# A change to a kernel

A Trainium2 kernel in raw Bass. Each change is traced through the code before it is run; then its result is given, and at the end why.

## The inputs

From the reference program:

~~~python
kernel_name = 'mk_adj_resnorm_d4_adj_r2_69b877'
~~~

The reference program's inputs, by name, type and shape:

~~~text
x: float32 [16, 512, 128]
adj: float32 [16, 512, 512]
L0_gnn_W: float32 [7, 144, 128]
L0_gnn_W_edges: float32 [7, 16]
L0_gnn_b: float32 [512, 128]
L1_gnn_bn1_gamma: float32 [128]
L1_gnn_bn1_beta: float32 [128]
L1_gnn_bn1_mean: float32 [128]
L1_gnn_bn1_var: float32 [128]
L1_gnn_w1: float32 [128, 128]
L1_gnn_b1: float32 [128]
L1_gnn_bn2_gamma: float32 [128]
L1_gnn_bn2_beta: float32 [128]
L1_gnn_bn2_mean: float32 [128]
L1_gnn_bn2_var: float32 [128]
L1_gnn_w2: float32 [128, 128]
L1_gnn_b2: float32 [128]
L1_gnn_w_skip: float32 [128, 128]
L1_gnn_b_skip: float32 [128]
L2_gnn_eps: float32 [1]
L2_gnn_W1: float32 [128, 256]
L2_gnn_b1: float32 [256]
L2_gnn_W2: float32 [256, 128]
L2_gnn_b2: float32 [128]
L3_gnn_w_se: float32 [3, 128]
L3_gnn_b_se: float32 [3]
L3_gnn_conv1_w: float32 [128, 128, 1]
L3_gnn_bn1_g: float32 [128]
L3_gnn_bn1_b: float32 [128]
L3_gnn_bn1_m: float32 [128]
L3_gnn_bn1_v: float32 [128]
L3_gnn_conv2_w: float32 [128, 128, 17]
L3_gnn_bn2_g: float32 [128]
L3_gnn_bn2_b: float32 [128]
L3_gnn_bn2_m: float32 [128]
L3_gnn_bn2_v: float32 [128]
L3_gnn_w_msg: float32 [128, 128]
L3_gnn_b_msg: float32 [128]
L3_gnn_w_ih: float32 [384, 256]
L3_gnn_b_ih: float32 [384]
L3_gnn_w_hh: float32 [384, 128]
L3_gnn_b_hh: float32 [384]
~~~

## The kernel

This version passes the check below. Parts that the changes do not touch are left out, as marked.

~~~python
from contextlib import ExitStack
import numpy as np
import concourse.bass as bass
from concourse import mybir
F32 = mybir.dt.float32
F16 = mybir.dt.float16
BF16 = mybir.dt.bfloat16
I32 = mybir.dt.int32
ALU = mybir.AluOpType
ACT = mybir.ActivationFunctionType
AX_X = mybir.AxisListType.X
P = 128
B, N, C = 16, 512, 128
T = N // P
# ... lines 15 to 17 left out
HALF = N // 2
HPAD = HALF + PAD
SX = 16.0
SW = 256.0
SE = 1024.0
DOWN = 1.0 / SW
# ... lines 24 to 29 left out
WCOLS = {}
# ... lines 31 to 38 left out
NRAW = WCOLS["tap_sums"][0]
# ... lines 40 to 48 left out
def row_masks():
    m = np.zeros((P, NM), np.float32)
    for t in range(T):
        for first, count, mask, less in ((ROW_AT, 4, MASK_ROW, LESS_ROW), (COL_AT, 4, MASK_COL, LESS_COL),
                                         (ONE_AT, 2, MASK_ONE, LESS_ONE)):
            for j in range(count):
                m[QUAD * t + first + j, mask] = SW
# ... lines 56 to 59 left out
def adj_resnorm(nc, x, xT, adj, adjT, weights, edge_w, edge_f, bias_rows, vecs, gin_b2, rel_b, ident, masks,
                bn_eps, out):
    ctx = ExitStack()
    with ctx:
        def sb(name, shape, dt=F32):
# ... lines 65 to 71 stand in the diff
        at_keep = sb("at_keep", [P, T, N])
        setup_view = at_keep[:].rearrange("p t n -> p (t n)")
        rows_f = setup_view[:, 0:NREL * C]
        rows_b = setup_view[:, NREL * C:NREL * C + 3 * C]
# ... lines 76 to 108 left out
        at_hi, at_lo = sb("at_hi", [P, T, N], F16), sb("at_lo", [P, T, N], F16)
        bt_hi, bt_lo = sb("bt_hi", [P, T, N], F16), sb("bt_lo", [P, T, N], F16)
        edge_w_sb = bt_hi[0:REL].rearrange("p t n -> p (t n)").bitcast(F32)[:, 0:NREL * C]\
            .rearrange("p (r c) -> p r c", r=NREL)
        tap_sums = bt_lo[:].rearrange("p t n -> p (t n)").bitcast(F32)
        x_hi, x_lo = sb("x_hi", [P, T, C], F16), sb("x_lo", [P, T, C], F16)
# ... lines 115 to 117 left out
        sum_rows = sb("sum_rows", [P, P], F16)
        sum_rows_b = sb("sum_rows_b", [P, P], F16)
        x_bias = sb("x_bias", [P, T, C])
        ax_hi, ax_lo = sb("ax_hi", [P, N], F16), sb("ax_lo", [P, N], F16)
        atx_hi, atx_lo = sb("atx_hi", [P, N], F16), sb("atx_lo", [P, N], F16)
        y1, y2, y3 = (sb(f"y{k}", [P, T, C]) for k in (1, 2, 3))
        rel_max, gcn2_out, x2_bias = y1, y2, y3
        x1 = sb("x1", [P, T, C])
# ... lines 126 to 134 left out
        x1_skip = sb("x1_skip", [P, T, C])
        p2_hi, p2_lo = sb("p2_hi", [P, N], F16), sb("p2_lo", [P, N], F16)
        x2 = sb("x2", [P, T, C])
        x2_hi, x2_lo = sb("x2_hi", [P, T, C], F16), sb("x2_lo", [P, T, C], F16)
# ... lines 139 to 144 left out
        x3T_hi, x3T_lo = sb("x3T_hi", [P, N], F16), sb("x3T_lo", [P, N], F16)
# ... lines 146 to 152 left out
        expd = shared[:, 0:2 * N].rearrange("p (t n) -> p t n", t=2)
        kern = shared[:, 2 * N:6 * N].rearrange("p (t n) -> p t n", t=T)
        hid = expd
        at = 6 * N
        h1 = shared[:, at:at + 3 * HALF].rearrange("p (e u) -> p e u", e=3)
# ... lines 158 to 164 stand in the diff
        half_var = [sb(f"half_var{k}", [P, T]) for k in range(4)]
        newton = [sb(f"newton{k}", [P, T]) for k in range(4)]
        newton_t = [sb(f"newton_t{k}", [P, T]) for k in range(4)]
        minus_mean = [sb(f"minus_mean{k}", [P, T]) for k in range(4)]
# ... lines 169 to 180 left out
        pa = ctx.enter_context(nc.psum_tensor("pa", [P, 4, N], F32))
        pb = ctx.enter_context(nc.psum_tensor("pb", [P, 2, N], F32))
# ... lines 183 to 206 left out
        rel_read = [sem(f"rel_read{t}") for t in range(T)]
# ... lines 208 to 218 left out
        dve_step = sem("dve_step")
        pool_step = sem("pool_step")
        def W(name, lo=0, width=None):
            a, b = WCOLS[name]
            b = b if width is None else a + lo + width
            return w_hi[:, a + lo:b], w_lo[:, a + lo:b]
        class Counts:
            def __init__(self, eng, i):
                if isinstance(i, int):
                    at = {k: i + k for k in range(-3, 3)}
                    self.has_in, self.has_a, self.has_b, self.has_c, self.has_d = (
                        0 <= g < B for g in (i + 1, i, i - 1, i - 2, i - 3))
                    self.again_in, self.again_a, self.again_b, self.again_c, self.again_d = (
                        g > 0 for g in (i + 1, i, i - 1, i - 2, i - 3))
                else:
                    at = {k: eng.snap(i + k) for k in range(-3, 3)}
                    for value in at.values():
# ... lines 236 to 241 stand in the diff
            if prologue is not None:
                prologue()
            for i in range(4):
                iteration(i)
# ... lines 246 to 251 left out
        def _(sp):
# ... lines 253 to 266 left out
            def iteration(i):
                c = Counts(sp, i)
                if c.has_in:
                    g = i + 1
                    sp.wait_ge(s["a_lo_done"], c.prev_in)
                    sp.dma_start(a_in[:], adj[g].rearrange("(t p) m -> p t m", p=P)).then_inc(s["a_loaded"], 16)
                    sp.wait_ge(s["x_lo_done"], c.prev_in)
# ... lines 274 to 279 left out
                if c.has_b:
                    if c.again_b:
                        sp.wait_ge(kern_done[T - 1], c.prev_b)
                    else:
                        sp.wait_ge(s["ranks_done"], 3)
# ... lines 285 to 292 left out
        def _(pool):
# ... lines 294 to 308 left out
            def step(ins):
                steps[0] += 1
                return ins.then_inc(pool_step, 1)
# ... lines 312 to 336 left out
            def iteration(i):
                c = Counts(pool, i)
                if c.has_b:
                    if c.again_b:
                        pool.wait_ge(s["x3_done"], c.prev_b)
                    pool.wait_ge(s["bt_done"], c.n_b)
# ... lines 343 to 345 left out
                    nc.gpsimd.tensor_tensor(diag_sum[:], diag_sum[:], diagonal[:].unsqueeze(1).to_broadcast([P, T, P]),
                                            ALU.add).then_inc(s["diag_sum_done"], 1)
                if c.has_c:
                    pool.wait_ge(s["h1_done"], c.n_c)
                    nc.gpsimd.tensor_tensor(h1[:, 2], h1[:, 0], h1[:, 1], ALU.add).then_inc(s["h1_sum_done"], 1)
# ... lines 351 to 353 left out
                if c.has_b:
                    pool.wait_ge(s["gcn2_done"], c.n_b)
                    nc.gpsimd.tensor_tensor(y2[:], gcn2_out[:], x1_skip[:], ALU.add).then_inc(s["y2_done"], 1)
                    pool.wait_ge(s["diag_hi_done"], c.n_b)
                    for k in range(2):
                        ins = lo_part(diag_lo[k], diag_sum[:, 2 * k:2 * k + 2], diag_hi[k])
                    ins.then_inc(s["diag_done"], 1)
# ... lines 361 to 363 left out
                if c.has_b:
                    pool.wait_ge(seed_done[1], c.n_b)
# ... lines 366 to 369 left out
                if c.has_a:
                    pool.wait_ge(seed_done[0], c.n_a)
                    newton_steps(0, SX).then_inc(norm_done[0], 1)
                if c.has_c:
                    for t in range(2, T):
                        pool.wait_ge(kern_hi_done[t], c.n_c)
                        ins = lo_part(kern_lo[:, t], kern[:, t], kern_hi[:, t])
                    ins.then_inc(s["kern_lo_done"], 1)
                    pool.wait_ge(s["msg_hi_done"], c.n_c)
                    lo_part(msg_lo[:], msg, msg_hi[:]).then_inc(s["msg_lo_done"], 1)
                if c.has_b:
                    pool.wait_ge(s["x2_done"], c.n_b)
                    nc.gpsimd.tensor_tensor(x2_bias[:], x2[:], gin_b2_sb[:].unsqueeze(1).to_broadcast([P, T, C]),
                                            ALU.add).then_inc(s["x2_bias_done"], 1)
                if c.has_in:
                    pool.wait_ge(s["y1_done"], c.prev_in)
                    pool.wait_ge(s["x_hi_done"], c.n_in)
                    nc.gpsimd.tensor_tensor(x_bias[:], x_in[:], rel_b_sb[:], ALU.add).then_inc(s["x_bias_done"], 1)
# ... lines 388 to 393 left out
                if c.has_a:
                    pool.wait_ge(s["g1_hi_done"], c.n_a)
                    lo_part(g1_lo[:], g1, g1_hi[:]).then_inc(s["g1_lo_done"], 1)
                if c.has_b:
                    pool.wait_ge(seed_done[2], c.n_b)
# ... lines 399 to 403 left out
            def prologue():
                pool.wait_ge(s["x_hi_done"], 1)
                nc.gpsimd.tensor_tensor(x_bias[:], x_in[:], rel_b_sb[:], ALU.add).then_inc(s["x_bias_done"], 1)
# ... lines 407 to 410 left out
                nc.gpsimd.tensor_tensor(tap_sums.rearrange("p (j c) -> p j c", c=C), taps[:, :, 1], taps[:, :, 0],
                                        ALU.add).then_inc(s["tap_sums_done"], 1)
            run(iteration, pool, prologue)
        @block.scalar
        def _(act):
            def weights_hi_rest():
# ... lines 417 to 419 left out
                nc.scalar.activation(w_hi[:, NRAW:], tap_sums, ACT.Copy, scale=SW).then_inc(s["w_hi_done"], 1)
            def hi_from(dst, src, scale=DOWN):
                return nc.scalar.activation(dst, src, ACT.Copy, scale=scale)
            def adjacency(src, hi, way, node_tiles):
                for t in node_tiles:
                    ins = nc.scalar.activation(hi[:, t], src[:, t], ACT.Copy, scale=SW,
                                               accum_out=sums[:, 2 * t + way:2 * t + way + 1])
                return ins
            def normalize(k, src, dst):
                for t in range(T):
                    ins = nc.scalar.activation(dst[:, t], src[:, t], ACT.Identity, scale=rstd[k][:, t:t + 1],
# ... lines 431 to 438 left out
            def kernel_hi(t, c):
                act.wait_ge(kern_done[t], c.n_c)
                hi_from(kern_hi[:, t], kern[:, t], 1.0).then_inc(kern_hi_done[t], 1)
            def iteration(i):
                c = Counts(act, i)
                loaded = 16 * c.n_in if isinstance(i, int) else act.snap(i * 16 + 32)
                loaded_x = 32 * c.n_in if isinstance(i, int) else act.snap(i * 32 + 64)
                if c.has_a:
                    act.wait_ge(s["ax_psum"], c.n_a)
                    hi_from(ax_hi[:], pa[:, 0]).then_inc(s["ax_hi_done"], 1)
                if c.has_c:
                    act.wait_ge(s["x3T_psum"], c.n_c)
                    hi_from(x3T_hi[:], pb[:, 0], 1.0).then_inc(s["x3T_hi_done"], 1)
# ... lines 452 to 459 stand in the diff
                    act.wait_ge(s["conv1_psum"], c.n_c)
                    nc.scalar.activation(h1[:, 0:2].rearrange("p e u -> p u e"),
                                         pc[:, 0].rearrange("p (u e) -> p u e", e=2), ACT.Relu,
                                         scale=conv1_scale[:], bias=conv1_shift[:]).then_inc(s["h1_done"], 1)
                if c.has_in:
# ... lines 465 to 467 left out
                if c.has_b:
                    act.wait_ge(s["p2_psum"], c.n_b)
                    hi_from(p2_hi[:], pb[:, 0]).then_inc(s["p2_hi_done"], 1)
                    act.wait_ge(s["diag_sum_done"], c.n_b)
                    for k in range(2):
                        ins = hi_from(diag_hi[k], diag_sum[:, 2 * k:2 * k + 2], 1.0)
                    ins.then_inc(s["diag_hi_done"], 1)
                if c.has_c:
                    act.wait_ge(s["h1_sum_done"], c.n_c)
                    hi_from(h1_hi[:, :, PAD // 2:PAD // 2 + HALF], h1, 1.0).then_inc(s["h1_hi_done"], 1)
                if c.has_in:
                    adjacency(a_in, a_hi, 0, range(2, T)).then_inc(s["a_hi_done"], 1)
                if c.has_c:
                    act.wait_ge(s["featT_psum"], c.n_c)
                    hi_from(left_rows[:], pc[:, 0].bitcast(BF16)[0:KD, 0:N], 1.0).then_inc(s["left_done"], 1)
                if c.has_b:
                    act.wait_ge(s["gcn2_psum"], c.n_b)
                    nc.scalar.activation(relu_part[:], tiles(pb[:, 1]), ACT.Relu, scale=(1.0 - LRELU) * DOWN)\
                        .then_inc(s["relu2_done"], 1)
                if c.has_in:
                    act.wait_ge(s["x_loaded"], loaded_x)
                    hi_from(x_hi[:], x_in[:], SX).then_inc(s["x_hi_done"], 1)
                if c.has_c:
                    distance_exp(0, c)
                    distance_exp(1, c)
                    kernel_hi(0, c)
                if c.has_a and not c.again_a:
                    weights_hi_rest()
# ... lines 496 to 501 stand in the diff
                    distance_exp(3, c)
                    act.wait_ge(s["msg_psum"], c.n_c)
                    nc.scalar.activation(msg, tiles(pc[:, 0]), ACT.Relu, scale=DOWN).then_inc(s["msg_done"], 1)
                if c.has_b:
                    act.wait_ge(norm_done[1], c.n_b)
                    normalize(1, y2, x2).then_inc(s["x2_done"], 1)
                    act.wait_ge(s["x2_done"], c.n_b)
                    hi_from(x2_hi[:], x2[:], 1.0).then_inc(s["x2_hi_done"], 1)
                if c.has_c:
                    kernel_hi(2, c)
                    act.wait_ge(s["msg_done"], c.n_c)
                    hi_from(msg_hi[:], msg, 1.0).then_inc(s["msg_hi_done"], 1)
                if c.has_a:
                    act.wait_ge(norm_done[0], c.n_a)
                    normalize(0, y1, x1).then_inc(s["x1_done"], 1)
                    act.wait_ge(s["x1_done"], c.n_a)
                    hi_from(x1_hi[:], x1[:], 1.0).then_inc(s["x1_hi_done"], 1)
                if c.has_c:
                    kernel_hi(3, c)
                    if c.again_c:
                        act.wait_ge(s["y4_done"], c.prev_c)
                    hi_from(x3_true[:], x3T[:], 1.0 / SX).then_inc(s["x3_true_done"], 1)
                if c.has_c:
                    act.wait_ge(s["conv_sum_done"], c.n_c)
# ... lines 526 to 528 left out
                    hi_from(xc_hi[:], xc, 1.0).then_inc(s["xc_hi_done"], 1)
                if c.has_b:
                    act.wait_ge(s["agg_psum"], c.n_b)
                    hi_from(agg_hi[:], pb[:, 0]).then_inc(s["agg_hi_done"], 1)
                if c.has_a:
                    act.wait_ge(s["p1_psum"], c.n_a)
                    hi_from(p1_hi[:], pa[:, 2]).then_inc(s["p1_hi_done"], 1)
                if c.has_in:
                    act.wait_ge(s["bt_done"], c.prev_in)
                    act.wait_ge(s["at_loaded"], loaded)
                    adjacency(at_in, at_hi, 1, range(0, 2)).then_inc(at_hi_done[0], 1)
                if c.has_b:
                    for k in range(2):
                        act.wait_ge(hid_psum[k], c.n_b)
                        nc.scalar.activation(hid[:, k], pb[:, 1 - k], ACT.Relu, scale=DOWN, bias=gin_b1[:, k:k + 1])\
                            .then_inc(hid_done[k], 1)
                    for k in range(2):
                        act.wait_ge(hid_done[k], c.n_b)
                        ins = hi_from(hid_hi[:, k], hid[:, k], 1.0)
                    ins.then_inc(hid_hi_done, 1)
                if c.has_in and not c.has_b:
                    adjacency(at_in, at_hi, 1, range(2, T)).then_inc(at_hi_done[1], 1)
                if c.has_a:
                    for k in range(2):
                        bank = pa[:, k].rearrange("p (t h c) -> p t h c", t=2, h=2)
                        act.wait_ge(gcn1_psum[k], c.n_a)
                        nc.scalar.activation(relu_part[:, 2 * k:2 * k + 2], bank[:, :, 0], ACT.Relu,
                                             scale=(1.0 - LRELU) * DOWN).then_inc(relu1_done[k], 1)
                if c.has_in and c.has_b:
                    adjacency(at_in, at_hi, 1, range(2, T)).then_inc(at_hi_done[1], 1)
                if c.has_a:
                    act.wait_ge(s["g1_done"], c.n_a)
                    hi_from(g1_hi[:], g1, 1.0).then_inc(s["g1_hi_done"], 1)
                if c.has_c:
                    act.wait_ge(s["nmp_psum"], c.n_c)
                    hi_from(nmp_hi[:], pc[:, 0], 1.0 / SE).then_inc(s["nmp_hi_done"], 1)
# ... lines 565 to 570 left out
                if c.has_d:
# ... lines 572 to 574 left out
                    normalize(3, tiles(pa[:, 3]), result).then_inc(s["result_done"], 1)
# ... lines 576 to 579 left out
                if c.has_b:
                    act.wait_ge(norm_done[2], c.n_b)
# ... lines 582 to 586 left out
            def prologue():
                act.wait_ge(s["at_loaded"], 16)
                for k in range(2):
                    adjacency(at_in, at_hi, 1, range(2 * k, 2 * k + 2)).then_inc(at_hi_done[k], 1)
                act.wait_ge(s["x_loaded"], 2 * 16)
                hi_from(x_hi[:], x_in[:], SX).then_inc(s["x_hi_done"], 1)
                hi_from(xT_hi[:], xT_in[:], SX).then_inc(s["xT_hi_done"], 1)
# ... lines 594 to 596 left out
                nc.scalar.activation(w_hi[:, 0:NFRONT], w_raw[:, 0:NFRONT], ACT.Copy, scale=SW)\
                    .then_inc(s["w_hi_done"], 1)
            run(iteration, act, prologue)
        @block.vector
        def _(dve):
            v = nc.vector
            steps = [0]
            def step(ins):
                steps[0] += 1
                ins.then_inc(dve_step, 1)
                return steps[0]
# ... lines 608 to 668 left out
            def prepare_weights():
# ... lines 670 to 679 left out
                dve.wait_ge(s["w_hi_done"], 1)
# ... lines 681 to 683 left out
                v.tensor_copy(bn_tmp[:, 1:2], bn_shift[:, 0:1]).then_inc(s["ranks_done"], 1)
            def gcn_rows():
                dve.wait_ge(s["biases_loaded"], 3 * 16)
                step(v.tensor_scalar(gin_b2_sb[:], gin_b2_sb[:], SX, None, ALU.mult))
                step(v.tensor_scalar(rows_b[:], bias_sb[:, 0:3 * C], mask(MASK_ONE), None, ALU.mult))
                dve.wait_ge(dve_step, steps[0])
                step(v.scalar_tensor_tensor(out=rows_f[:, 0:3 * C], in0=pb[:, 0, 0:3 * C], scalar=mask(MASK_ROW),
                                            in1=rows_b[:], op0=ALU.mult, op1=ALU.add))
                round_rows(3 * C)
                place(rank_all[:, 0:3 * C], slice(0, 3 * C), LESS_BOTH)
                to_own_partitions(rank_gcn, 3 * C)
                step(v.tensor_scalar(bn_tmp[:, 3:4], vec[:, VEC_EPS:VEC_EPS + 1], SW, SW, ALU.mult, ALU.add))
                dve.wait_ge(dve_step, steps[0])
                step(v.tensor_scalar(diagonal[:], ident_f[:], bn_tmp[:, 3:4], None, ALU.mult))
                dve.wait_ge(dve_step, steps[0])
                v.tensor_copy(bn_tmp[:, 0:1], bn_shift[:, 0:1]).then_inc(s["ranks_done"], 1)
            def layer3_biases():
                step(v.tensor_scalar(rows_f[:, 0:C + 4], bias_sb[:, BCOLS["msg"][0]:BCOLS["se"][1]], SW, None, ALU.mult))
                round_rows(C + 4)
# ... lines 703 to 714 stand in the diff
            def lo_from(dst, src, hi, scale=DOWN):
                return v.scalar_tensor_tensor(out=dst, in0=src, scalar=scale, in1=hi, op0=ALU.mult,
                                              op1=ALU.subtract)
            def norm_stats(k, src, src_scale):
# ... lines 719 to 724 left out
                halved = step(v.tensor_scalar(half_var[k][:], mean_var[k][:, :, 1], LN_EPS * src_scale * src_scale,
                                              0.5, ALU.add, ALU.mult))
# ... lines 727 to 730 left out
            def x_lo_part(n):
                dve.wait_ge(s["x_hi_done"], n)
                lo_from(x_lo[:], x_in[:], x_hi[:], SX).then_inc(s["x_lo_done"], 1)
            def xT_lo_part(n):
                dve.wait_ge(s["xT_hi_done"], n)
                lo_from(xT_lo[:], xT_in[:], xT_hi[:], SX).then_inc(s["xT_lo_done"], 1)
            def adjacency_lo(n):
                dve.wait_ge(s["a_hi_done"], n)
                lo_from(a_lo[:], a_in[:], a_hi[:], SW).then_inc(s["a_lo_done"], 1)
            def adjacencyT_lo(k, n):
                half = slice(2 * k, 2 * k + 2)
                dve.wait_ge(at_hi_done[k], n)
                ins = lo_from(at_lo[:, half], at_in[:, half], at_hi[:, half], SW)
                if k == 0:
                    step(ins)
                else:
                    ins.then_inc(s["at_lo_done"], 1)
# ... lines 748 to 755 left out
            def prologue():
                adjacencyT_lo(0, 1)
                adjacencyT_lo(1, 1)
                x_lo_part(1)
                relation_rows()
                xT_lo_part(1)
                adjacency_lo(1)
# ... lines 763 to 766 left out
                dve.wait_ge(dve_step, steps[0])
                v.sem_clear(dve_step)
                steps[0] = 0
# ... lines 770 to 775 stand in the diff
                    dve.wait_ge(rel_psum[t], c.n_a)
                    v.tensor_reduce(rel_max[:, t], seven.rearrange("p (r c) -> p c r", r=NREL), AX_X, ALU.max)\
                        .then_inc(rel_read[t], 1)
                def kernel_tile(t):
                    dve.wait_ge(exp_done[t], c.n_c)
                    if t == 0:
# ... lines 782 to 793 stand in the diff
                    v.tensor_scalar(feat[:, :, 0:3], pf[:, :, 0:3], 2.0 / (SX * SW), None, ALU.mult)\
                        .then_inc(s["feat_read"], 1)
                    dve.wait_ge(s["feat_read"], c.n_c)
# ... lines 797 to 799 left out
                    step(v.tensor_reduce(feat[:, :, 3], feat_sq[:], AX_X, ALU.add))
# ... lines 801 to 803 left out
                    step(v.tensor_tensor(feat_rest[:], feat[:], feat_parts[:, :, 0], ALU.subtract))
# ... lines 805 to 807 left out
                    step(v.tensor_tensor(feat_parts[:, :, 2], feat_rest[:], feat_parts[:, :, 1], ALU.subtract))
# ... lines 809 to 812 left out
                    left = feat_cols[:, :, 0:KD].rearrange("p t (a b d) -> p t a b d", a=3, b=3)
                    for a in range(3):
                        ins = v.tensor_scalar(left[:, :, a, :, 0:3],
# ... lines 816 to 826 stand in the diff
                if c.has_a:
                    relation_max(0)
                if c.has_c:
# ... lines 830 to 832 left out
                if c.has_a:
                    relation_max(1)
                if c.has_b:
                    dve.wait_ge(s["relu2_done"], c.n_b)
                    v.scalar_tensor_tensor(out=gcn2_out[:], in0=tiles(pb[:, 1]), scalar=LRELU * DOWN,
                                           in1=relu_part[:], op0=ALU.mult, op1=ALU.add).then_inc(s["gcn2_done"], 1)
# ... lines 839 to 842 left out
                if c.has_b:
                    dve.wait_ge(s["y2_done"], c.n_b)
                    norm_stats(1, y2, SX).then_inc(seed_done[1], 1)
                if c.has_a:
                    relation_max(3)
                if c.has_c:
                    kernel_tile(1)
                if c.has_a:
                    dve.wait_ge(s["x_bias_done"], c.n_a)
                    dve.wait_ge(rel_read[T - 1], c.n_a)
                    v.scalar_tensor_tensor(out=y1[:], in0=rel_max[:], scalar=1.0 / (SX * SW), in1=x_bias[:],
# ... lines 854 to 867 stand in the diff
                    x3_parity = x3T[:].rearrange("p (u e) -> p e u", e=2)
                    dve.wait_ge(s["conv2_psum"], c.n_c)
                    even_first = step(v.scalar_tensor_tensor(out=conv_sum[:, 0], in0=even_psum, scalar=conv2_scale[:],
                                                             in1=x3_parity[:, 0], op0=ALU.mult, op1=ALU.add))
                    step(v.scalar_tensor_tensor(out=conv_sum[:, 1], in0=sum_psum, scalar=conv2_scale[:],
                                                in1=x3_parity[:, 1], op0=ALU.mult, op1=ALU.add))
                    dve.wait_ge(dve_step, steps[0])
                    step(v.scalar_tensor_tensor(out=conv_sum[:, 1], in0=even_psum, scalar=conv2_minus[:],
                                                in1=conv_sum[:, 1], op0=ALU.mult, op1=ALU.add))
                if c.has_in and c.has_c:
                    x_lo_part(c.n_in)
                    xT_lo_part(c.n_in)
                if c.has_c:
                    dve.wait_ge(s["conv2_odd_psum"], c.n_c)
                    dve.wait_ge(dve_step, even_first)
                    step(v.scalar_tensor_tensor(out=conv_sum[:, 0], in0=odd_psum[:, 0:HALF], scalar=conv2_scale[:],
                                                in1=conv_sum[:, 0], op0=ALU.mult, op1=ALU.add))
                    dve.wait_ge(dve_step, steps[0] - 1)
                    v.scalar_tensor_tensor(out=conv_sum[:, 1], in0=odd_psum[:, 1:HALF + 1], scalar=conv2_minus[:],
                                           in1=conv_sum[:, 1], op0=ALU.mult, op1=ALU.add)\
                        .then_inc(s["conv_sum_done"], 1)
# ... lines 889 to 910 stand in the diff
                    adjacencyT_lo(0, c.n_in)
                if c.has_in and not c.has_b:
                    adjacencyT_lo(1, c.n_in)
                if c.has_d:
                    dve.wait_ge(s["y4T_psum"], c.n_d)
                    norm_stats(3, tiles(pa[:, 3]), 2.0).then_inc(seed_done[3], 1)
                if c.has_b:
                    dve.wait_ge(hid_hi_done, c.n_b)
                    for k in range(2):
                        ins = v.tensor_tensor(hid_lo[:, k], hid[:, k], hid_hi[:, k], ALU.subtract)
                    ins.then_inc(s["hid_lo_done"], 1)
                if c.has_a:
                    for k in range(2):
                        bank = pa[:, k].rearrange("p (t h c) -> p t h c", t=2, h=2)
                        pair = slice(2 * k, 2 * k + 2)
                        dve.wait_ge(relu1_done[k], c.n_a)
# ... lines 927 to 932 stand in the diff
                    hi_cols = sums_hi()
                    if c.has_b:
                        adjacencyT_lo(1, c.n_in)
                    dve.wait_ge(dve_step, hi_cols)
                    sums_lo().then_inc(s["sum_cols_done"], 1)
                if c.has_c:
                    dve.wait_ge(s["nmp_hi_done"], c.n_c)
                    lo_from(nmp_lo[:], pc[:, 0], nmp_hi[:], 1.0 / SE).then_inc(s["nmp_lo_done"], 1)
                if c.has_b:
                    dve.wait_ge(s["x2_bias_done"], c.n_b)
                    dve.wait_ge(s["gin_psum"], c.n_b)
                    v.scalar_tensor_tensor(out=y3[:], in0=tiles(pb[:, 1]), scalar=DOWN, in1=x2_bias[:],
                                           op0=ALU.mult, op1=ALU.add).then_inc(s["y3_done"], 1)
                    dve.wait_ge(s["y3_done"], c.n_b)
                    norm_stats(2, y3, SX).then_inc(seed_done[2], 1)
                if c.has_c:
                    dve.wait_ge(s["hidden_done"], c.n_c)
# ... lines 950 to 964 stand in the diff
                    v.scalar_tensor_tensor(out=hidden_n[:], in0=hidden_n[:], scalar=0.5, in1=input_bank,
                                           op0=ALU.mult, op1=ALU.add).then_inc(s["n_pre_done"], 1)
                    dve.wait_ge(s["cand_done"], c.n_c)
                    dve.wait_ge(s["x3_true_done"], c.n_c)
                    step(v.tensor_tensor(x_minus, x3_true[:], cand[:], ALU.subtract))
                    step(v.tensor_tensor(x_plus, x3_true[:], cand[:], ALU.add))
                    dve.wait_ge(s["update_done"], c.n_c)
                    dve.wait_ge(dve_step, steps[0])
                    step(v.scalar_tensor_tensor(out=x_minus, in0=gates[:, 1], scalar=1.0, in1=x_minus,
                                                op0=ALU.add, op1=ALU.mult))
                    dve.wait_ge(dve_step, steps[0])
                    v.scalar_tensor_tensor(out=y4, in0=x_plus, scalar=2.0, in1=x_minus,
                                           op0=ALU.mult, op1=ALU.add).then_inc(s["y4_done"], 1)
# ... lines 978 to 983 left out
        def _(pe):
# ... lines 985 to 989 left out
            def over_nodes(dst, left, right):
                for t in range(T):
                    last = product(dst, (left[0][:, t], left[1][:, t]), (right[0][:, t], right[1][:, t]),
                                   start=(t == 0), stop=t == T - 1)
                return last
            def nodes(pair, t):
                return pair[0][:, t * P:(t + 1) * P], pair[1][:, t * P:(t + 1) * P]
            A, AT, BT = (a_hi, a_lo), (at_hi, at_lo), (bt_hi, bt_lo)
# ... lines 998 to 1002 left out
            def shift_products():
# ... lines 1004 to 1006 left out
                nc.tensor.matmul(pb[:, 0, 0:2 * C], shift_bc[:, 0], w_raw[:, a:b], start=True, stop=True)
                a, b = WCOLS["gcn2"]
                nc.tensor.matmul(pb[:, 0, 2 * C:3 * C], shift_bc[:, 1], w_raw[:, a:b], start=True, stop=True)\
                    .then_inc(s["rank_psum"], 1)
            def iteration(i):
                c = Counts(pe, i)
                def adjacency_x():
                    pe.wait_ge(s["at_lo_done"], c.n_a)
                    pe.wait_ge(s["x_lo_done"], c.n_a)
                    if c.again_a:
                        pe.wait_ge(s["gcn1_free"], c.prev_a)
                    over_nodes(pa[:, 0], (x_hi, x_lo), AT).then_inc(s["ax_psum"], 1)
# ... lines 1019 to 1026 stand in the diff
                        .then_inc(s["sum_psum"], 1)
                def relations(t):
                    f = 2 if t % 2 == 0 else 0
                    if t == 0:
                        if c.again_c:
                            pe.wait_ge(s["conv_sum_done"], c.prev_c)
                        if c.again_d:
                            pe.wait_ge(s["result_done"], c.prev_d)
                        pe.wait_ge(s["sum_rows_done"], c.n_a)
                        pe.wait_ge(s["xT_lo_done"], c.n_a)
                        pe.wait_ge(s["atx_lo_done"], c.n_a)
                    if t >= 2:
                        pe.wait_ge(rel_read[t - 2], c.n_a)
                    if t == 0 and not c.again_a:
                        pe.wait_ge(s["w_hi_done"], 1)
                        pe.wait_ge(s["ranks_done"], 1)
                    nc.tensor.matmul(pa[:, f], sum_rows[:], rank_rel[:, t, 0:4 * C], start=True, stop=False)
                    product(pa[:, f, 0:2 * C], nodes((ax_hi, ax_lo), t), W("rel", 0, 2 * C), False, False)
                    product(pa[:, f, 2 * C:4 * C], nodes((atx_hi, atx_lo), t), W("rel", 2 * C, 2 * C), False, True)
                    nc.tensor.matmul(pa[:, f + 1, 0:3 * C], sum_rows[:], rank_rel[:, t, 4 * C:], start=True,
# ... lines 1047 to 1052 stand in the diff
                def gcn_first():
# ... lines 1054 to 1059 stand in the diff
                        last = product(dst, nodes((p1_hi, p1_lo), t), W("gcn1"), False, True)
                        if t % 2:
# ... lines 1062 to 1070 stand in the diff
                    over_nodes(pb[:, 0], (g1_hi, g1_lo), BT).then_inc(s["p2_psum"], 1)
                def gcn_second():
                    pe.wait_ge(s["p2_lo_done"], c.n_b)
                    if c.has_c:
                        pe.wait_ge(s["feat_read"], c.n_c)
                    for t in range(T):
                        dst = tiles(pb[:, 1])[:, t]
                        nc.tensor.matmul(dst, sum_rows_b[:], rank_gcn[:, t, 2 * C:], start=True, stop=False)
                        last = product(dst, nodes((p2_hi, p2_lo), t), W("gcn2"), False, True)
                    last.then_inc(s["gcn2_psum"], 1)
                def gin_aggregate():
                    pe.wait_ge(s["x2_lo_done"], c.n_b)
                    if c.has_c:
                        pe.wait_ge(exp_done[T - 1], c.n_c)
                    pe.wait_ge(s["diag_done"], c.n_b)
# ... lines 1086 to 1091 stand in the diff
                def gin_out():
                    pe.wait_ge(s["hid_lo_done"], c.n_b)
                    for t in range(T):
                        dst = tiles(pb[:, 1])[:, t]
# ... lines 1096 to 1105 left out
                def conv1():
                    pe.wait_ge(s["x3T_lo_done"], c.n_c)
                    if c.again_c:
                        pe.wait_ge(s["n_pre_done"], c.prev_c)
                    product(pc[:, 0], W("conv1"), (x3T_hi[:], x3T_lo[:]), True, True).then_inc(s["conv1_psum"], 1)
# ... lines 1111 to 1125 left out
                def distances(t):
# ... lines 1127 to 1129 left out
                    if t == 1 and c.has_b:
                        pe.wait_ge(s["p2_lo_done"], c.n_b)
# ... lines 1132 to 1155 left out
                def conv2_odd(taps):
                    if taps[0] == 1 and c.has_a:
                        pe.wait_ge(rel_read[2], c.n_a)
# ... lines 1159 to 1164 left out
                def nmp():
                    pe.wait_ge(s["msg_lo_done"], c.n_c)
                    pe.wait_ge(s["kern_lo_done"], c.n_c)
                    over_nodes(pc[:, 0], (msg_hi, msg_lo), (kern_hi, kern_lo)).then_inc(s["nmp_psum"], 1)
# ... lines 1169 to 1172 left out
                def gru_gates():
                    if c.has_b:
                        pe.wait_ge(hid_done[1], c.n_b)
# ... lines 1176 to 1182 left out
                    if c.has_b:
                        pe.wait_ge(s["y3_done"], c.n_b)
# ... lines 1185 to 1187 left out
                def transpose_y4():
# ... lines 1189 to 1193 left out
                    for t in range(T):
                        last = nc.tensor.transpose(pa[:, 3, t * P:(t + 1) * P], y4[:, t * P:(t + 1) * P], ident_f[:])
                    last.then_inc(s["y4T_psum"], 1)
                order = [("a", adjacency_x), ("c", transpose_x3), ("a", adjacencyT_x), ("c", conv1), ("c", features),
                         ("b", gcn_p2), ("a", relations, 0), ("c", feature_rows), ("a", relations, 1),
                         ("b", gcn_second), ("a", relations, 2), ("c", distances, 0), ("c", distances, 1),
                         ("a", relations, 3), ("c", conv2_even, range(0, 6)), ("c", distances, 2),
                         ("c", distances, 3), ("c", conv2_even, range(6, 9)), ("c", messages),
# ... lines 1202 to 1207 stand in the diff
                        stage(*args)
            run(iteration, pe)
def kernel(**inputs):
    import numpy as _np
# ... lines 1212 to 1257 left out
~~~

## The check

Each version is built for the chip and then run in the instruction-level simulator with its race detector on. The run must end, and the outputs must be finite and agree with the reference within bounds. A version can fail by a data race, a semaphore race, a deadlock, NaN or inf, wrong values, a read of memory that it has not written, or a refusal by the build. The simulator fills memory that was never written with NaN and refuses most reads of bytes that still belong to an earlier tile.

## Change 1, to the kernel above

~~~diff
--- before.py
+++ after.py
@@ -65,7 +65,7 @@
             return ctx.enter_context(nc.sbuf_tensor(name, shape, dt))
         def sem(name):
             return ctx.enter_context(nc.semaphore(name))
-        shared = sb("shared", [P, 11 * N + HALF])
+        shared = sb("shared", [P, NRAW + N])
         w_raw = shared[:, 0:NRAW]
         w_hi = sb("w_hi", [P, NW], F16)
         w_lo = sb("w_lo", [P, NW], F16)
@@ -158,7 +158,9 @@
         at += 3 * HALF
         conv_sum = shared[:, at:at + N].rearrange("p (e u) -> p e u", e=2)
         xc = shared[:, at + N:at + 2 * N]
-        msg, g1 = (shared[:, at + k * N:at + (k + 1) * N].rearrange("p (t c) -> p t c", t=T) for k in (2, 3))
+        msg = shared[:, at + 2 * N:at + 3 * N].rearrange("p (t c) -> p t c", t=T)
+        assert at + 3 * N <= NRAW
+        g1 = shared[:, NRAW:NRAW + N].rearrange("p (t c) -> p t c", t=T)
         stats = [sb(f"stats{k}", [P, T, 6]) for k in range(4)]
         mean_var = [sb(f"mean_var{k}", [P, T, 2]) for k in range(4)]
         rstd = [sb(f"rstd{k}", [P, T]) for k in range(4)]
@@ -236,6 +238,8 @@
                         eng.to_reg(value)
                     self.has_in = self.has_a = self.has_b = self.has_c = self.has_d = True
                     self.again_in = self.again_a = self.again_b = self.again_c = self.again_d = True
+                self.early = isinstance(i, int) and i in (0, 1)
+                self.made_early = isinstance(i, int) and i in (1, 2)
                 self.n_in, self.n_a, self.n_b, self.n_c, self.n_d = (at[k] for k in (2, 1, 0, -1, -2))
                 self.prev_in, self.prev_a, self.prev_b, self.prev_c, self.prev_d = (at[k] for k in (1, 0, -1, -2, -3))
         def run(iteration, eng, prologue=None):
@@ -452,8 +456,9 @@
                     act.wait_ge(s["x3T_lo_done"], c.n_c)
                     hi_from(x3T[:], pb[:, 0], 1.0).then_inc(s["x3T_done"], 1)
                 if c.has_a:
-                    act.wait_ge(s["atx_psum"], c.n_a)
-                    hi_from(atx_hi[:], pa[:, 1]).then_inc(s["atx_hi_done"], 1)
+                    if not c.made_early:
+                        act.wait_ge(s["atx_psum"], c.n_a)
+                        hi_from(atx_hi[:], pa[:, 1]).then_inc(s["atx_hi_done"], 1)
                     act.wait_ge(s["sum_psum"], c.n_a)
                     hi_from(sum_rows[:], pa[:, 2].bitcast(F16)[:, 0:P], 1.0).then_inc(s["sum_rows_done"], 1)
                 if c.has_c:
@@ -496,6 +501,9 @@
                 if c.has_in:
                     act.wait_ge(rel_psum[T - 1], c.prev_in)
                     hi_from(xT_hi[:], xT_in[:], SX).then_inc(s["xT_hi_done"], 1)
+                if c.early:
+                    act.wait_ge(s["atx_psum"], c.n_in)
+                    hi_from(atx_hi[:], pa[:, 1]).then_inc(s["atx_hi_done"], 1)
                 if c.has_c:
                     distance_exp(2, c)
                     kernel_hi(1, c)
@@ -703,12 +711,15 @@
                 place(rank_msg[:], slice(0, C + 4), LESS_SECOND, 2)
                 dve.wait_ge(dve_step, steps[0])
                 v.tensor_copy(bn_tmp[:, 2:3], bn_shift[:, 0:1]).then_inc(s["ranks_done"], 1)
+            def tap_sums_lo():
+                dve.wait_ge(s["w_hi_done"], 2)
+                step(v.scalar_tensor_tensor(out=w_lo[:, NRAW:], in0=tap_sums, scalar=SW, in1=w_hi[:, NRAW:],
+                                            op0=ALU.mult, op1=ALU.subtract))
+                dve.wait_ge(dve_step, steps[0])
             def weights_lo():
                 dve.wait_ge(s["w_hi_done"], 2)
                 step(v.scalar_tensor_tensor(out=w_lo[:, NFRONT:NRAW], in0=w_raw[:, NFRONT:], scalar=SW,
                                             in1=w_hi[:, NFRONT:NRAW], op0=ALU.mult, op1=ALU.subtract))
-                step(v.scalar_tensor_tensor(out=w_lo[:, NRAW:], in0=tap_sums, scalar=SW, in1=w_hi[:, NRAW:],
-                                            op0=ALU.mult, op1=ALU.subtract))
                 dve.wait_ge(dve_step, steps[0])
                 dve.wait_ge(s["consts_set"], 10)
                 v.tensor_copy(bn_tmp[:, 0:1], bn_shift[:, 0:1]).then_inc(s["w_lo_done"], 1)
@@ -770,6 +781,24 @@
             def iteration(i):
                 c = Counts(dve, i)
                 kept = 16 * c.n_c if isinstance(i, int) else dve.snap(i * 16 - 16)
+                def x2_lo_part():
+                    dve.wait_ge(s["x2_hi_done"], c.n_b)
+                    v.tensor_tensor(x2_lo[:], x2[:], x2_hi[:], ALU.subtract).then_inc(s["x2_lo_done"], 1)
+                def hand_on():
+                    if c.again_a:
+                        dve.wait_ge(s["agg_psum"], c.prev_a)
+                    step(v.tensor_copy(bt_hi[:], at_hi[:]))
+                    step(v.tensor_copy(bt_lo[:], at_lo[:]))
+                    v.tensor_copy(sum_rows_b[:], sum_rows[:]).then_inc(s["bt_done"], 1)
+                def skip_sum():
+                    if c.again_a:
+                        dve.wait_ge(s["y2_done"], c.prev_a)
+                    for k in range(2):
+                        bank = pa[:, k].rearrange("p (t h c) -> p t h c", t=2, h=2)
+                        pair = slice(2 * k, 2 * k + 2)
+                        ins = v.scalar_tensor_tensor(out=x1_skip[:, pair], in0=bank[:, :, 1], scalar=DOWN,
+                                                     in1=x1[:, pair], op0=ALU.mult, op1=ALU.add)
+                    ins.then_inc(s["gcn1_free"], 1)
                 def relation_max(t):
                     f = 2 if t % 2 == 0 else 0
                     seven = pa[:, f:f + 2].rearrange("p b n -> p (b n)")[:, 0:NREL * C]
@@ -782,12 +811,20 @@
                         dve.wait_ge(s["at_kept"], kept)
                     v.scalar_tensor_tensor(out=kern[:, t], in0=expd[:, t % 2], scalar=SE, in1=at_keep[:, t],
                                            op0=ALU.mult, op1=ALU.mult).then_inc(kern_done[t], 1)
+                if c.has_b and not c.again_b:
+                    layer3_biases()
+                    weights_lo()
+                if c.has_c:
+                    dve.wait_ge(s["x3T_hi_done"], c.n_c)
+                    v.tensor_tensor(x3T_lo[:], pb[:, 0], x3T_hi[:], ALU.subtract).then_inc(s["x3T_lo_done"], 1)
                 if c.has_a:
                     dve.wait_ge(s["ax_hi_done"], c.n_a)
                     lo_from(ax_lo[:], pa[:, 0], ax_hi[:]).then_inc(s["ax_lo_done"], 1)
-                if c.has_c:
-                    dve.wait_ge(s["x3T_hi_done"], c.n_c)
-                    v.tensor_tensor(x3T_lo[:], pb[:, 0], x3T_hi[:], ALU.subtract).then_inc(s["x3T_lo_done"], 1)
+                if c.has_a and not c.made_early:
+                    dve.wait_ge(s["atx_hi_done"], c.n_a)
+                    lo_from(atx_lo[:], pa[:, 1], atx_hi[:]).then_inc(s["atx_lo_done"], 1)
+                if c.has_a and not c.again_a:
+                    gcn_rows()
                 if c.has_c:
                     dve.wait_ge(s["feat_psum"], c.n_c)
                     pf = pb[:, 1, 0:4 * T].rearrange("p (t d) -> p t d", t=T)
@@ -816,11 +853,6 @@
                                               feat_parts[:, :, a, 0:3].unsqueeze(2).to_broadcast([P, T, 3, 3]),
                                               0.5, None, ALU.mult)
                     ins.then_inc(s["feat_cols_done"], 1)
-                if c.has_a:
-                    dve.wait_ge(s["atx_hi_done"], c.n_a)
-                    lo_from(atx_lo[:], pa[:, 1], atx_hi[:]).then_inc(s["atx_lo_done"], 1)
-                    if not c.again_a:
-                        gcn_rows()
                 if c.has_b:
                     dve.wait_ge(s["p2_hi_done"], c.n_b)
                     lo_from(p2_lo[:], pb[:, 0], p2_hi[:]).then_inc(s["p2_lo_done"], 1)
@@ -854,14 +886,20 @@
                                            op0=ALU.mult, op1=ALU.add).then_inc(s["y1_done"], 1)
                     dve.wait_ge(s["y1_done"], c.n_a)
                     norm_stats(0, y1, 1.0).then_inc(seed_done[0], 1)
-                if c.has_a and not c.again_a:
-                    weights_lo()
+                if c.early:
+                    x_lo_part(c.n_in)
+                    if c.has_b:
+                        x2_lo_part()
+                    adjacency_lo(c.n_in)
+                    if not c.has_b:
+                        tap_sums_lo()
+                    dve.wait_ge(s["atx_hi_done"], c.n_in)
+                    lo_from(atx_lo[:], pa[:, 1], atx_hi[:]).then_inc(s["atx_lo_done"], 1)
                 if c.has_c:
                     kernel_tile(2)
                     kernel_tile(3)
-                if c.has_b:
-                    dve.wait_ge(s["x2_hi_done"], c.n_b)
-                    v.tensor_tensor(x2_lo[:], x2[:], x2_hi[:], ALU.subtract).then_inc(s["x2_lo_done"], 1)
+                if c.has_b and not c.early:
+                    x2_lo_part()
                 if c.has_c:
                     dve.wait_ge(s["x3T_done"], c.n_c)
                     even_psum, sum_psum, odd_psum = pc[:, 1, 0:HALF], pc[:, 1, HALF:N], pa[:, 3]
@@ -889,22 +927,15 @@
                 if c.has_a:
                     dve.wait_ge(s["x1_hi_done"], c.n_a)
                     v.tensor_tensor(x1_lo[:], x1[:], x1_hi[:], ALU.subtract).then_inc(s["x1_lo_done"], 1)
-                if c.has_in:
-                    if not c.has_c:
-                        x_lo_part(c.n_in)
-                        xT_lo_part(c.n_in)
+                if c.early:
+                    xT_lo_part(c.n_in)
+                elif c.has_in:
                     adjacency_lo(c.n_in)
                 if c.has_b:
                     dve.wait_ge(s["agg_hi_done"], c.n_b)
                     lo_from(agg_lo[:], pb[:, 0], agg_hi[:]).then_inc(s["agg_lo_done"], 1)
                 if c.has_a:
-                    if not c.again_a:
-                        layer3_biases()
-                    if c.again_a:
-                        dve.wait_ge(s["agg_psum"], c.prev_a)
-                    step(v.tensor_copy(bt_hi[:], at_hi[:]))
-                    step(v.tensor_copy(bt_lo[:], at_lo[:]))
-                    v.tensor_copy(sum_rows_b[:], sum_rows[:]).then_inc(s["bt_done"], 1)
+                    hand_on()
                     dve.wait_ge(s["p1_hi_done"], c.n_a)
                     lo_from(p1_lo[:], pa[:, 2], p1_hi[:]).then_inc(s["p1_lo_done"], 1)
                 if c.has_in:
@@ -927,6 +958,8 @@
                         ins = v.scalar_tensor_tensor(out=g1[:, pair], in0=bank[:, :, 0], scalar=LRELU * DOWN,
                                                      in1=relu_part[:, pair], op0=ALU.mult, op1=ALU.add)
                     ins.then_inc(s["g1_done"], 1)
+                if c.early:
+                    skip_sum()
                 if c.has_in:
                     dve.wait_ge(at_hi_done[1], c.n_in)
                     dve.wait_ge(s["sum_psum"], c.prev_in)
@@ -950,15 +983,8 @@
                     dve.wait_ge(s["reset_done"], c.n_c)
                     step(v.scalar_tensor_tensor(out=hidden_n[:], in0=gates[:, 0], scalar=1.0, in1=hidden_n[:],
                                                 op0=ALU.add, op1=ALU.mult))
-                if c.has_a:
-                    if c.again_a:
-                        dve.wait_ge(s["y2_done"], c.prev_a)
-                    for k in range(2):
-                        bank = pa[:, k].rearrange("p (t h c) -> p t h c", t=2, h=2)
-                        pair = slice(2 * k, 2 * k + 2)
-                        ins = v.scalar_tensor_tensor(out=x1_skip[:, pair], in0=bank[:, :, 1], scalar=DOWN,
-                                                     in1=x1[:, pair], op0=ALU.mult, op1=ALU.add)
-                    ins.then_inc(s["gcn1_free"], 1)
+                if c.has_a and not c.early:
+                    skip_sum()
                 if c.has_c:
                     dve.wait_ge(s["input_psum"], c.n_c)
                     dve.wait_ge(dve_step, steps[0])
@@ -1019,8 +1045,9 @@
                     if not c.again_a:
                         shift_products()
                 def adjacencyT_x():
-                    pe.wait_ge(s["a_lo_done"], c.n_a)
-                    over_nodes(pa[:, 1], (x_hi, x_lo), A).then_inc(s["atx_psum"], 1)
+                    if not c.made_early:
+                        pe.wait_ge(s["a_lo_done"], c.n_a)
+                        over_nodes(pa[:, 1], (x_hi, x_lo), A).then_inc(s["atx_psum"], 1)
                     pe.wait_ge(s["consts_set"], 10)
                     pe.wait_ge(s["sum_cols_done"], c.n_a)
                     nc.tensor.transpose(pa[:, 2].bitcast(F16)[:, 0:P], sum_cols[:], ident_h[:])\
@@ -1047,6 +1074,11 @@
                                      stop=False)
                     product(pa[:, f + 1, 0:3 * C], nodes((xT_hi, xT_lo), t), W("rel", 4 * C, 3 * C), False, True)\
                         .then_inc(rel_psum[t], 1)
+                def next_adjacencyT_x():
+                    pe.wait_ge(s["a_lo_done"], c.n_in)
+                    pe.wait_ge(s["x_lo_done"], c.n_in)
+                    pe.wait_ge(rel_read[T - 1], c.n_a)
+                    over_nodes(pa[:, 1], (x_hi, x_lo), A).then_inc(s["atx_psum"], 1)
                 def gcn_p1():
                     pe.wait_ge(s["x1_lo_done"], c.n_a)
                     over_nodes(pa[:, 2], (x1_hi, x1_lo), AT).then_inc(s["p1_psum"], 1)
@@ -1054,6 +1086,8 @@
                     pe.wait_ge(s["p1_lo_done"], c.n_a)
                     if not c.again_a:
                         pe.wait_ge(s["ranks_done"], 2)
+                    if c.early:
+                        pe.wait_ge(s["atx_lo_done"], c.n_in)
                     for t in range(T):
                         dst = pa[:, t // 2, (t % 2) * 2 * C:(t % 2 + 1) * 2 * C]
                         nc.tensor.matmul(dst, sum_rows[:], rank_gcn[:, t, 0:2 * C], start=True, stop=False)
@@ -1062,9 +1096,6 @@
                             last.then_inc(gcn1_psum[t // 2], 1)
                 def gcn_p2():
                     pe.wait_ge(s["g1_lo_done"], c.n_b)
-                    if not c.again_b:
-                        pe.wait_ge(s["ranks_done"], 3)
-                        pe.wait_ge(s["w_lo_done"], 1)
                     pe.wait_ge(s["bt_done"], c.n_b)
                     if c.has_c:
                         pe.wait_ge(s["x3T_done"], c.n_c)
@@ -1086,6 +1117,9 @@
                     over_nodes(pb[:, 0], (x2_hi, x2_lo), BT).then_inc(s["agg_psum"], 1)
                 def gin_hidden():
                     pe.wait_ge(s["agg_lo_done"], c.n_b)
+                    if not c.again_b:
+                        pe.wait_ge(s["ranks_done"], 3)
+                        pe.wait_ge(s["w_lo_done"], 1)
                     for k in range(2):
                         product(pb[:, 1 - k], W("gin1", k * C, C), (agg_hi[:], agg_lo[:]), True, True)\
                             .then_inc(hid_psum[k], 1)
@@ -1202,6 +1236,8 @@
                          ("c", conv2_sum, range(0, 9)), ("c", conv2_odd, range(1, 9)), ("b", gin_aggregate),
                          ("a", gcn_p1), ("d", transpose_y4), ("b", gin_hidden), ("a", gcn_first), ("c", nmp),
                          ("c", gru_hidden), ("b", gin_out), ("c", gru_gates)]
+                if c.early:
+                    order.insert(order.index(("a", relations, 3)) + 1, ("a", next_adjacencyT_x))
                 present = {"a": c.has_a, "b": c.has_b, "c": c.has_c, "d": c.has_d}
                 for step_name, stage, *args in order:
                     if present[step_name]:
~~~

### Trace

1. Hunks in order.
- `shared` becomes `[P, NRAW + N]`, `g1` moves to columns `NRAW:NRAW+N`, and an assert is added on `at + 3 * N`.
- `Counts` gains `early` (i = 0, 1) and `made_early` (i = 1, 2).
- ACT: `atx_hi` from `pa[:, 1]` is skipped when `made_early`, and made after `xT_hi` when `early`. Semaphores `atx_psum`, `atx_hi_done`.
- DVE setup: `tap_sums_lo` is split from `weights_lo` (`w_lo[:, NRAW:]`, `tap_sums` in `bt_lo`).
- DVE helpers: `x2_lo_part`, `hand_on`, `skip_sum`.
- DVE start: `layer3_biases`/`weights_lo` move to the first has_b trip; `x3T_lo`, `ax_lo`, `atx_lo` and `gcn_rows` are reordered.
- DVE middle: an early block with `x_lo`, `x2_lo`, `a_lo`, tap sums, `atx_lo`; later `xT_lo_part`, `hand_on`, `skip_sum` placements.
- PE: `adjacencyT_x` skips its product when `made_early`; `next_adjacencyT_x` writes `pa[:, 1]`; `gcn_first` waits for `atx_lo_done`; the waits for `ranks_done` 3 and `w_lo_done` move from `gcn_p2` to `gin_hidden`; the order list gains an entry.

2. Space and `g1`. `at` before `msg` is 6·512 + 3·256 = 3840, so `at + 3 * N` is 5376. The old size was 5888 and the old `g1` was 5376:5888. NRAW's value is on left-out lines, so the assert cannot be evaluated. Since the old buffer held `w_raw`, NRAW ≤ 5888, so growth is at most 512 fp32, 2 KiB per partition. The new `g1` begins where `w_raw = shared[:, 0:NRAW]` ends, so g1's trip-0 write cannot destroy raw weights that `weights_lo` reads at trip 1.

3. Are the other aliases safe while `weights_lo` waits? `hid` occupies the start of `shared` and is first written at i = 1 after `hid_psum`, whose PE stage now waits for `w_lo_done` 1. `expd`, `kern` and `msg` need has_c, i ≥ 2. `tap_sums` lies in `bt_lo`, overwritten by `hand_on` at i = 0. `tap_sums_lo()` runs before it in the `if not c.has_b` branch and ends with `dve.wait_ge(dve_step, steps[0])`. `at_keep` holds `rows_f`, and SP waits `ranks_done` 3 before its first load. These close.

4. Does `gcn_second` read `w_lo` without a wait at i = 1? It waits `p2_lo_done`, and DVE issues `p2_lo` after `weights_lo`, which waits on its own `dve_step`. Ordered.

5. Counts: `n_in = i + 2`, `n_a = i + 1`, `n_b = i`, `prev_in = i + 1`. `a_lo_done` receives 1 in the prologue, 2 at i = 0, 3 at i = 1. `atx_psum` receives 1 from `adjacencyT_x` and 2 from `next_adjacencyT_x`, both at i = 0, then 3 from the latter at i = 1. At i = 2 `made_early` skips a repeat. At i = 3 the ordinary path gives 4 = `n_a`. The counts agree.

6. Trip 0 by hand. PE finishes `relations` 3, then waits `a_lo_done` 2, `x_lo_done` 2, `rel_read[3]` 1. DVE after `norm_stats(0)` does `x_lo_part(2)` (ACT's `x_hi` precedes the early block), skips `x2_lo_part`, and does `adjacency_lo(2)` (ACT's `a_hi` is also earlier). `tap_sums_lo` needs `w_hi_done` 2, from `weights_hi_rest`, again before ACT's early wait. PE then produces `atx_psum` 2, ACT `atx_hi_done` 2, DVE `atx_lo_done` 2. No cycle at i = 0.

7. Bank 1 of `pa`: relation 3 uses `f = 0`, hence banks 0 and 1, and `rel_read[T - 1]` guards the new write. `gcn_first` writes banks 0 and 1 and waits `atx_lo_done` at `n_in`; DVE's read there follows ACT's read through `atx_hi_done`. `atx_hi` is rewritten after ACT waits `rel_psum[T - 1]` at `prev_in` = `n_a`, so its last PE reader has completed; the Trainium skill's TensorE page states that matmuls complete in program order. Closed.

8. Trip 1, has_b true and `early` true. DVE after `norm_stats(0, ...)`: `x_lo_part(3)`, then `if c.has_b: x2_lo_part()`, then `adjacency_lo(3)`. `x2_lo_part` begins `dve.wait_ge(s["x2_hi_done"], c.n_b)`, value 1. Who raises it, and where? ACT does, with `hi_from(x2_hi[:], x2[:], 1.0).then_inc(s["x2_hi_done"], 1)`, in the has_b block after `normalize(1, y2, x2)`. No earlier trip has has_b, so the semaphore is 0 at this point.

9. Where is ACT's early block relative to that line? The order at i = 1 is: `x_hi`; `rel_psum[T - 1]` wait and `xT_hi`; then `if c.early: act.wait_ge(s["atx_psum"], c.n_in)` with value 3; only afterwards `norm_done[1]`, `x2` and `x2_hi`. ACT therefore stays at `atx_psum` 3 before producing `x2_hi`.

10. Can PE raise `atx_psum` to 3 without DVE? `next_adjacencyT_x` begins `pe.wait_ge(s["a_lo_done"], c.n_in)`, value 3. The only source of the third increment is DVE's `adjacency_lo(3)`, behind `x2_lo_part`. The later `elif c.has_in: adjacency_lo(c.n_in)` is not taken when early, and lies further on anyway.

11. The cycle at i = 1: ACT waits for PE (`atx_psum` 3), PE waits for DVE (`a_lo_done` 3), DVE waits for ACT (`x2_hi_done` 1). All three are in-order streams and no timing choice enters. `run` calls `iteration(i)` with Python ints 0 to 3, so i = 1 does take this path.

12. Remaining places. `skip_sum` at i = 1 waits `y2_done` 1, which Pool makes from `gcn2_done` at i = 1; no fault there. `hand_on` keeps its `agg_psum` wait. The left-out SP loads of `x_in` and `xT_in` carry waits that cannot be judged; the printed `a_in` reload waits `a_lo_done`. The move of `gcn_rows` still precedes `gcn_first`, which waits `ranks_done` 2.

13. Weighing: no race or wrong value is shown in trip 0, and the three-engine cycle in trip 1 is certain on every schedule. The NRAW assert is unseen and remains the small alternative of a refusal. The forecast is that the run stops in iteration 1 with ACT, PE and DVE waiting on each other.

Verdict before the run: it deadlocks (chance of passing: 3 in 100).

### Result

The version failed with a data race.

~~~text
PsumBankConflict: PSUM bank conflict (core 0): DVE READ(pa) and the earlier PE WRITE(pa) both use PSUM bank 0, partitions 0-31, and nothing orders them: the earlier instruction is PE instruction #156 and engine DVE is only synchronized with PE instructions through #130.
Prior Instruction I-3109 :  PE Matmult out=[dt.float32@pa_set:[[2048, 128], [1, 256]]] in=[dt.float16@w_hi_set:[[6404, 128], [1, 256]], dt.float16@ax_hi_set+128:[[512, 128], [1, 128]]] start_tensor_calc=False stop_tensor_calc=False tile_size=(128, 128) tile_position=(0, 0) 
Current Instruction I-1887 : DVE TensorScalarPtr wait:S[ax_hi_done]>=2 out=[dt.float16@ax_lo_set:[[512, 128], [1, 512]]] in=[dt.float32@pa_set:[[2048, 128], [1, 512]], 0.00390625, dt.float16@ax_hi_set:[[512, 128], [1, 512]]] op0=AluOpType.mult reverse0=False op1=AluOpType.subtract reverse1=False apply_transpose=False is_tensor_scalar_addr=False is_scalar_tensor_tensor=True is_tensor_tensor_scan=False negate_second_output=False  update:S[ax_lo_done]++1
~~~

## Trying a fix

The DVE read waits for `ax_hi_done` 2, so it is trip 1's `ax_lo`. The PE write starts at `ax_hi` column 128 and fills 256 columns of bank 0: the first product of `relations(1)`. `relations` never waits for `ax_lo_done`; its `atx_lo_done` wait at `c.n_a` covered `ax_lo`, issued earlier on DVE. `next_adjacencyT_x` lets DVE raise `atx_lo_done` to 2 in trip 0, so in trips 1 and 2 that wait guards neither bank 0 nor the `ax_lo` operand. An explicit wait in `relations(0)` must cover both. The cycle of steps 8 to 11 is also real: `x2_lo_part` stands before `adjacency_lo`, while ACT makes `x2_hi` after its `atx_psum` wait. Running `x2_lo_part` after the early block breaks it and keeps the early product; moving ACT's block would also do.

~~~diff
--- before.py
+++ after.py
@@ -889,6 +889,4 @@
                 if c.early:
                     x_lo_part(c.n_in)
-                    if c.has_b:
-                        x2_lo_part()
                     adjacency_lo(c.n_in)
                     if not c.has_b:
@@ -899,5 +897,5 @@
                     kernel_tile(2)
                     kernel_tile(3)
-                if c.has_b and not c.early:
+                if c.has_b:
                     x2_lo_part()
                 if c.has_c:
@@ -1062,4 +1060,5 @@
                         pe.wait_ge(s["sum_rows_done"], c.n_a)
                         pe.wait_ge(s["xT_lo_done"], c.n_a)
+                        pe.wait_ge(s["ax_lo_done"], c.n_a)
                         pe.wait_ge(s["atx_lo_done"], c.n_a)
                     if t >= 2:
~~~

`ax_lo_done` gains one per trip and reaches `c.n_a` before DVE needs any relation, so the new wait adds no cycle and orders both the bank and the operand. In trip 1, `a_lo_done` 3 no longer depends on `x2_hi_done`, so PE, ACT and DVE proceed in turn. The risk lies in left-out lines: whether `gcn1` falls below `NFRONT`, now that `weights_lo` runs in trip 1, the assert on `NRAW`, and further orderings once carried by `atx_lo_done`. Chance of passing: 82 in 100.

The patched version passed the check.

The run confirms that no race or deadlock is left and that the `NRAW` assert holds; the patched version was not run on a chip. Nothing tested the hunks apart, so that the cycle would have hung is read from the code. The patch cures the fault and keeps the early product in trips 0 and 1. It gives up only the place of `x2_lo_part` before `adjacency_lo` in trip 1.

## Why change 1 failed

What protected these lines before the change was issue order on DVE: `atx_lo` came after `ax_lo` in each trip, so one count stood for both. `xT_lo_done` and `sum_rows_done` do not replace it: the first is already 2 when trip 1 begins, and the second comes from ACT, which in trip 1 makes `sum_rows` without having waited for DVE's `ax_lo`. `rel_read[t - 2]` applies only from t = 2.

The Trainium skill's PSUM page gives the rule: a TensorE write and a VectorE read of one bank and quadrant must be kept apart by a semaphore. A chip could be harmed too: by that page an overlap raises an error and can corrupt the read, and even without an overlap the residual may be computed from overwritten data (not run).

The trace in hindsight. Step 5 checked only that the counts agree: "`atx_psum` receives 1 ... and 2 ... both at i = 0". It did not ask which waits the early count satisfies. Step 7 examined `pa` bank 1 and the write in `gcn_first`, and named bank 0 only as a target of relation 3 and `gcn_first`. No step visited DVE's read of `pa[:, 0]` for `ax_lo` or the readers of `ax_lo`, although the printed waits in `relations` had no `ax_lo_done`.

The cycle of steps 8 to 11 stands in the printed code, but the run did not reach it: DVE's `ax_lo` read comes before `x2_lo_part` in trip 1. Steps 8 to 11 hold. The forecast in step 13, that the run stops with ACT, PE and DVE waiting on each other, was wrong, because the race in the same trip is met first.

To carry over. When a change produces a value one trip earlier, list every wait on its semaphore and ask what else that wait covered through the producer's issue order. Here `atx_lo_done` had silently stood for `ax_lo_done`.
